# A change to a kernel

A Trainium2 kernel in raw Bass. Each change is traced through the code before it is run; then its result is given, and at the end why.

## The inputs

From the reference program:

~~~python
kernel_name = 'mk_conv_seq_d2_conv_nchw64_685f7f'
~~~

The reference program's inputs, by name, type and shape:

~~~text
x: float32 [32, 64, 56, 56]
L0_conv_W2: float32 [8, 8, 36]
L0_conv_b2: float32 [64]
L0_conv_W3: float32 [8, 8, 120]
L0_conv_b3: float32 [64]
L0_conv_beta2: float32 [1, 64, 1, 1]
L0_conv_beta3: float32 [1, 64, 1, 1]
L1_conv_w_inside: float32 [64, 64, 1, 1]
L1_conv_gamma1: float32 [64]
L1_conv_beta1: float32 [64]
L1_conv_mean1: float32 [64]
L1_conv_var1: float32 [64]
L1_conv_w_dw: float32 [64, 1, 3, 3]
L1_conv_gamma2: float32 [64]
L1_conv_beta2: float32 [64]
L1_conv_mean2: float32 [64]
L1_conv_var2: float32 [64]
~~~

## The kernel

This version passes the check below. Parts that the changes do not touch are left out, as marked.

~~~python
from contextlib import ExitStack
import numpy as np
import concourse.bass as bass
import concourse.mybir as mybir
F32 = mybir.dt.float32
F32R = mybir.dt.float32r
ALU = mybir.AluOpType
ACT = mybir.ActivationFunctionType
AX = mybir.AxisListType
C, H, W = 64, 56, 56
HW = H * W
G, CPG = 8, 8
EPS = 1e-5
NCH = 7
# ... lines 15 to 21 stand in the diff
GROUPS = [range(a, b) for a, b in ((0, 4), (4, 8), (8, 12), (12, 16), (16, 19), (19, 22), (22, 25))]
# ... lines 23 to 33 stand in the diff
    return next(b for b, r in enumerate(BATCHES) if t in r)
class Fill:
    def __init__(self, kind, n, i, j, first, last):
        self.kind, self.n, self.i, self.j, self.first, self.last = kind, n, i, j, first, last
        tiles = BATCHES[i] if kind == "g" else GROUPS[i]
        width = {"g": 1, "o": 2, "z": 4}[kind]
        tiles = [t for t in tiles if kind != "z" or t not in POOLED]
        if kind == "z" and i == POOLED_IN:
# ... lines 42 to 58 stand in the diff
    pe, dve, pool = [], [], []
    end_s, end_m, end_nm, end_a, end_r, end_p2, group_end, t_fill = {}, {}, {}, {}, {}, {}, {}, {}
    end_add, summed, image_end = {}, {}, {}
    tp = ta = td = tg = 0.0
    n_s = n_m = n_nm = n_r = n_ev = n_a = 0
    cur, at, mode = None, 0, 0
    cols = {"S": 128, "g": 128, "o": 64, "z": 32}
    def units_at(f, after):
        t, h = f.units[after][0]
        return end_add.get((f.n, POOLED[-1], f.j), inf) + LAT if t == SUM else 0.0
    while n_a < 2 * total or main or cur is not None or n_ev < len(fills) or adds or conv:
        t_s = inf
        if n_s < NP * total:
            before = n_s - 2 if mode == 128 else n_s - 1
            t_s = max(tp, end_m.get(before, -inf if before < 0 else inf) + LAT)
        t_op, pick = inf, None
        if cur is not None:
            t_op = max(tp, units_at(fills[cur], at))
        else:
            k = len(fills)
            free = -inf if k < 2 else cleared.get(k - 2, inf) + LAT
            s_now = n_s // NP
            if pre and pre[0].last < s_now:
                pick = pre
            elif main and max(end_p2.get(main[0].first, inf) + LAT, free) <= tp:
                pick = main
            elif pre and pre[0].first < s_now:
                pick = pre
            elif main:
                pick = main
            if pick:
                f = pick[0]
                t_op = max(tp, free, 0 if f.kind == "g" else max(end_p2.get(f.first, inf) + LAT, units_at(f, 0)))
        best_p = min(t_s, t_op)
        t_a = inf
        if n_a < 2 * total:
            s, part = divmod(n_a, 2)
            if n_a == 0:
                t_a = max(ta, end_nm.get(0, inf) + LAT)
            elif n_a == 2 * total - 1:
                t_a = max(ta, end_r.get(total - 1, inf) + LAT)
            elif part == 1:
                t_a = max(ta, end_nm.get(s + 1, inf) + LAT)
            else:
                t_a = max(ta, end_r.get(s - 1, inf) + LAT)
        cv = []
        if n_m < NP * total and n_m // NP == n_nm:
# ... lines 106 to 115 stand in the diff
        if n_r < total:
            cv.append((max(td, end_a.get(n_r, inf) + LAT), 1, "r"))
        if n_ev < len(fills) and n_ev in ended:
            cv.append((max(td, t_fill[n_ev] + LAT), 1.5, "ev"))
# ... lines 120 to 131 stand in the diff
        now = min(best_p, t_a, best_v[0], best_g[0])
# ... lines 133 to 139 stand in the diff
                end_p2[total - 1] = ta
            elif n_a % 2:
                end_a[n_a // 2 + 1] = ta
            else:
                end_p2[n_a // 2 - 1] = ta
            n_a += 1
        elif best_p == now:
            kind = "S" if t_s <= t_op else fills[cur].kind if cur is not None else pick[0].kind
            turn = 0 if cols[kind] == mode else 200 if kind == "S" else 140
# ... lines 149 to 155 stand in the diff
            else:
                if cur is None:
                    fills.append(pick.pop(0))
                    cur, at = len(fills) - 1, 0
                f = fills[cur]
                pe.append(("op", cur, at))
                tp = t_op + (224 if kind == "g" else 658) + turn
                t_fill[cur] = tp + 160
                at += 1
                if at == len(f.units):
                    ended[cur] = (n_s - 1) // NP
                    if f.kind == "z" and f.j == 1:
                        group_end[f.n, f.i] = tp + 160
                    if f.kind == "z" and f.i == POOLED_IN:
                        summed[f.n, f.j] = tp + 160
                    cur = None
        elif best_v[0] == now:
            t, _, what = best_v
            if what == "M":
                a, b = PIECES[n_m % NP]
                td = end_m[n_m] = t + 408 * (b - a) + 155
                dve.append(("M", n_m))
                n_m += 1
            elif what == "nm":
                td = end_nm[n_nm] = t + 150
                dve.append(("nm", n_nm))
                n_nm += 1
            elif what == "r":
                td = end_r[n_r] = t + 160
                dve.append(("r", n_r))
                n_r += 1
            else:
                td = cleared[n_ev] = t + 560
                f = fills[n_ev]
                if f.kind == "z" and f.i == len(GROUPS) - 1 and f.j == 1:
                    image_end[f.n] = td
                dve.append(("ev", n_ev))
                n_ev += 1
# ... lines 194 to 203 stand in the diff
                pool.append(("conv", n, step))
    return pe, dve, pool, fills, ended, max(tp, ta, td, tg)
def build(nc, a, out, n_img):
    x = a["x"].rearrange("n c h w -> n c (h w)")
    yd = nc.dram_tensor("yd", (n_img, C, HW), F32, kind="Internal").ap()
    hld = nc.dram_tensor("hld", (n_img, 2, 32, HW), F32, kind="Internal").ap()
    layer0(nc, a, x, yd, hld, n_img)
    attention(nc, a, yd, hld, out.rearrange("n c h w -> n c (h w)"), n_img)
def layer0(nc, a, x, yd, hld, n_img):
    ctx = ExitStack()
    with ctx:
        def sb(name, shape, dt=F32):
            return ctx.enter_context(nc.sbuf_tensor("l0_" + name, shape, dt))
        def sem(name):
            return ctx.enter_context(nc.semaphore("l0_" + name))
        X2 = [sb(f"X2{i}", [128, HW]) for i in range(NX)]
        YO = [sb(f"YO{i}", [128, HW]) for i in range(2)]
        TH = sb("TH", [128, HW // 4])
        HO = [sb(f"HO{i}", [128, HW // 4], F32R) for i in range(2)]
        LO = [sb(f"LO{i}", [128, HW // 4], F32R) for i in range(2)]
        XH = [sb(f"XH{i}", [128, CH], F32R) for i in range(2)]
        XX = [sb(f"XX{i}", [128, CH], F32R) for i in range(4)]
        P2 = [sb(f"P2{i}", [128, 2, CH]) for i in range(3)]
        XB = [sb(f"XB{i}", [128, 4, CH]) for i in range(3)]
        U = [sb(f"U{i}", [128, 4, CH]) for i in range(3)]
        self_ = sb("self", [128, 3, 128])
        sel = sb("sel", [128, 3, 128], F32R)
        R = sb("R", [128, 32])
        vec = sb("vec", [128, 2])
        Mm = sb("Mm", [128, 128])
        W3 = sb("W3", [128, 2, 128])
        W2 = sb("W2", [128, 2, 128])
        W1 = sb("W1", [128, 2, 128])
        WT = sb("WT", [128, 2, 128])
        be3 = sb("be3", [128, 2, 128])
        be2 = sb("be2", [128, 2, 128])
        bias = sb("bias", [128, 4])
        bt = sb("bt", [128, 3])
        SEL = ctx.enter_context(nc.psum_tensor("l0_SEL", [128, 2, 2, 512], F32))
        TY = [ctx.enter_context(nc.psum_tensor(f"l0_TY{i}", [128, 512], F32)) for i in range(4)]
        s_c = sem("c")
        s_ld = [sem(f"ld{i}") for i in range(NX)]
# ... lines 246 to 253 left out
        p_y = sem("py")
# ... lines 255 to 259 left out
        NU = NCH * n_img
# ... lines 261 to 264 left out
        def cols(u):
            return slice((u % NCH) * CH, (u % NCH + 1) * CH)
        block = ctx.enter_context(nc.Block())
        @block.sync
        def _(e):
            for dst, src in ((self_[:, :, :], a["sel"]), (Mm[:, :], a["Mm"]), (W3[:, :, :], a["W3"]),
                             (W2[:, :, :], a["W2"]), (W1[:, :, :], a["W1"]),
                             (R[:, :], a["R"]), (vec[:, :], a["vec"]), (bias[:, :], a["bias"])):
                e.dma_start(dst, src).then_inc(s_c, 16)
            for t, src in ((be3, a["be3"]), (be2, a["be2"])):
                for k in range(2):
                    e.dma_start(t[64 * k:64 * k + 64, :, :].rearrange("p m c -> p (m c)"),
                                src[k].partition_broadcast(64)).then_inc(s_c, 16)
# ... lines 278 to 283 left out
            def split_out(n):
                e.wait_ge(g_h, 2 * n + 2)
                for part, t in enumerate((HO[n % 2], LO[n % 2])):
                    for j in range(4):
                        w = slice(HW // 4 * j, HW // 4 * (j + 1))
                        e.dma_start(hld[n, part, :, w], t[32 * j:32 * j + 32, :].bitcast(F32)).then_inc(s_hl[n % 2], 16)
            for n in range(min(NX, n_img)):
                load(n)
            for n in range(n_img):
# ... lines 293 to 295 left out
                for j in range(4):
                    w = slice(HW // 4 * j, HW // 4 * (j + 1))
# ... lines 298 to 302 left out
                if n + NX < n_img:
# ... lines 304 to 306 left out
            split_out(n_img - 1)
            for n in range(max(0, n_img - 2), n_img):
# ... lines 309 to 311 left out
        def _(e):
            def masked(u):
# ... lines 314 to 318 left out
                e.tensor_scalar(XH[u % 2][:, :], X2[n % NX][:, cols(u)], vec[:, 1:2], 0.0, ALU.mult, ALU.add)\
# ... lines 320 to 335 left out
            for u in range(NU):
# ... lines 337 to 339 left out
                n, r = divmod(u - 12, NCH)
                if r == 0 and n >= 0:
                    split(n)
            for n in range(max(0, (NU - 1 - 12) // NCH + 1), n_img):
                split(n)
        @block.scalar
        def _(e):
            for u in range(NU):
# ... lines 348 to 350 left out
                e.activation(P2[u % 3][:, :, :], SEL[:, (3 * u) % 2, :, 0:CH], ACT.Square, bias=vec[:, 0:1])\
# ... lines 352 to 358 left out
        def _(e):
            k = [0]
            def link(ins):
                ins.then_inc(v_w, 1)
# ... lines 363 to 366 left out
            link(e.tensor_tensor(W3[:, :, :], W3[:, :, :], be3[:, :, :], ALU.mult))
            link(e.tensor_scalar(W3[:, :, :], W3[:, :, :], 0.1, None, ALU.mult))
            link(e.tensor_tensor(W2[:, :, :], W2[:, :, :], be2[:, :, :], ALU.mult))
            link(e.tensor_tensor(W3[:, :, :], W3[:, :, :], W2[:, :, :], ALU.add))
            link(e.tensor_tensor(W3[:, :, :], W3[:, :, :], W1[:, :, :], ALU.add))
            link(e.tensor_tensor(bt[:, 0:1], bias[:, 2:3], bias[:, 3:4], ALU.mult))
            link(e.tensor_scalar(bt[:, 1:2], bt[:, 0:1], 0.1, None, ALU.mult))
            link(e.tensor_tensor(bt[:, 2:3], bias[:, 0:1], bias[:, 1:2], ALU.mult))
            link(e.tensor_tensor(bt[:, 0:1], bt[:, 1:2], bt[:, 2:3], ALU.add))
# ... lines 376 to 379 left out
            def outer(u, j):
# ... lines 381 to 384 left out
                e.tensor_tensor(U[u % 3][:, j, :], TY[t_use(u, j) % 4][:, 0:CH], XB[u % 3][:, j, :], ALU.mult)\
                 .then_inc(v_t, 1)
            def close(u):
# ... lines 388 to 392 left out
                e.tensor_scalar(YO[n % 2][:, cols(u)], TY[y_use(u) % 4][:, 0:CH], bt[:, 0:1], None, ALU.add)\
# ... lines 394 to 401 left out
        def _(e):
            def select(u, s):
# ... lines 404 to 406 left out
                if i >= 2:
                    e.wait_ge(a_s, i - 1)
                for h in range(2):
                    r = slice(64 * h, 64 * h + 64)
                    ins = e.matmul(SEL[:, i % 2, h, 0:CH], sel[r, s, :], XX[u % 4][r, :], start=True, stop=True)
                ins.then_inc(p_sel, 1)
            def products(u, h):
                if h == 0:
                    e.wait_ge(a_s, 3 * u + 1)
                k = t_use(u, 2 * h + 1)
                if k >= 4:
                    e.wait_ge(v_t, k - 3)
                for j in range(2):
                    r = slice(64 * j, 64 * j + 64)
                    ins = e.matmul(TY[t_use(u, 2 * h + j) % 4][:, 0:CH], WT[r, h, :], P2[u % 3][r, h, :],
                                   start=True, stop=True)
                ins.then_inc(p_t, 1)
            def sums(u):
                e.wait_ge(v_t, max(t_use(u, 3) + 1, y_use(u) - 3))
                for m in range(4):
                    ins = e.matmul(TY[y_use(u) % 4][32 * m:32 * m + 32, 0:CH], R[:, :], U[u % 3][:, m, :],
                                   start=True, stop=True)
                ins.then_inc(p_y, 1)
            e.wait_ge(v_wt, 1)
            e.matmul(TY[0][:, 0:256], Mm[:, :], W3[:, :, :].rearrange("p m c -> p (m c)"), start=True, stop=True)\
             .then_inc(p_w, 1)
            for s in range(3):
                select(0, s)
            e.wait_ge(v_wt, 2)
            for u in range(NU):
                ahead = u + 1 < NU
                if ahead:
                    select(u + 1, 0)
                products(u, 0)
                if ahead:
                    select(u + 1, 1)
                products(u, 1)
                if ahead:
                    select(u + 1, 2)
                if u >= 1:
                    sums(u - 1)
# ... lines 448 to 454 stand in the diff
        def sb(name, shape, dt=F32):
            return ctx.enter_context(nc.sbuf_tensor("at_" + name, shape, dt))
        def sem(name):
# ... lines 458 to 464 stand in the diff
        ZACC = sb("ZACC", [128, 2, QC])
        OUTB = sb("OUTB", [128, HW // 2])
        CIN = sb("CIN", [128, 30, 58])
        ZB = sb("ZB", [128, 30, 56])
        ZP = sb("ZP", [128, HW])
        ZC = sb("ZC", [98, 32])
        MX = sb("MX", [128, 4, NP])
# ... lines 472 to 478 stand in the diff
        bq = sb("bq", [128, 5])
        w9 = sb("w9", [128, 9])
        PS = ctx.enter_context(nc.psum_tensor("at_S", [128, 2, 3, 512], F32))
        AV = [ctx.enter_context(nc.psum_tensor(f"at_AV{i}", [128, 512], F32)) for i in range(2)]
        att = nc.dram_tensor("att", (2, C, HW), F32, kind="Internal").ap()
        zd = nc.dram_tensor("zd", (2, HW), F32, kind="Internal").ap()
        rzd = nc.dram_tensor("rzd", (2, HW), F32, kind="Internal").ap()
# ... lines 486 to 491 stand in the diff
        s_rz = sem("rz")
        s_ep = sem("ep")
        s_out = sem("out")
        g_ms = sem("gms")
        g_w = sem("gw")
        g_done = sem("gdone")
        g_add = sem("gadd")
        a_sq = sem("asq")
        v_w = sem("vw")
        v_wt = sem("vwt")
        v_ms = sem("vms")
        v_nm = sem("vnm")
        v_fin = sem("vfin")
        v_m = sem("vm")
        v_r = sem("vr")
        v_ev = sem("vev")
        v_rc = sem("vrc")
        pe_s = sem("pes")
        pe_f = sem("pef")
        a_p1 = sem("ap1")
        a_p2 = sem("ap2")
        block = ctx.enter_context(nc.Block())
        def added(n, t, h):
            return 2 * (len(POOLED) * n + POOLED.index(t)) + h + 1
        def ready_at(n):
            return ended[index["z", n, len(GROUPS) - 1, 1]]
        @block.sync
        def _(e):
# ... lines 520 to 538 stand in the diff
                    e.wait_ge(pe_f, index["g", (k - 2) // 4, (k - 2) % 4, 0] + 1)
                r = BATCHES[b]
                lo, hi = 128 * r[0], min(128 * (r[-1] + 1), HW)
                e.dma_start(YT[k % 2][0:64, 0:hi - lo], yd[n, :, lo:hi]).then_inc(s_yt[k % 2], 16)
            def acc_out(n, kind, i):
                e.wait_ge(v_ev, index[kind, n, len(GROUPS) - 1, i] + 1)
                if kind == "o":
                    for h in range(2):
                        q = 2 * i + h
                        e.dma_start(att[n % 2, :, QC * q:QC * q + QC], ACC[64 * h:64 * h + 64, i, :])\
                         .then_inc(s_acc, 16)
                else:
                    for j in range(4):
                        q = 4 * i + j
                        e.dma_start(zd[n % 2, QC * q:QC * q + QC].rearrange("(o q) -> o q", o=1),
                                    ZACC[32 * j:32 * j + 1, i, :]).then_inc(s_acc, 16)
            def z_in(n):
                e.wait_ge(s_acc, 256 * (n + 1))
                e.dma_start(ZC[:, :], zd[n % 2].rearrange("(p f) -> p f", f=32)).then_inc(s_zc, 16)
            def z_out(n):
                if n >= 1:
                    e.wait_ge(g_done, n)
                    e.wait_ge(s_out, 32 * n)
                halves = [(slice(64 * h, 64 * h + 64), *((0, 29, 1) if h == 0 else (27, 56, 0)), h) for h in range(2)]
                for p, r0, r1, d0, h in halves:
                    e.dma_start(CIN[p, d0:d0 + 29, 1:57],
                                att[n % 2, :, W * r0:W * r1].rearrange("c (r w) -> c r w", w=W)).then_inc(s_ep, 16)
                    e.dma_start(OUTB[p, :], yd[n, :, HW // 2 * h:HW // 2 * (h + 1)]).then_inc(s_ep, 16)
                e.wait_ge(v_rc, n + 1)
                e.dma_start(rzd[n % 2].rearrange("(p f) -> p f", f=32), ZC[:, :]).then_inc(s_rz, 16)
                e.wait_ge(s_rz, 16 * (n + 1))
                for p, r0, r1, d0, h in halves:
                    e.dma_start(ZB[p, d0:d0 + 29, :].rearrange("p r w -> p (r w)"),
                                rzd[n % 2, W * r0:W * r1].partition_broadcast(64)).then_inc(s_ep, 16)
            def store(n):
                if n < n_img - 1:
                    e.wait_ge(g_done, n + 1)
                else:
                    e.wait_ge(v_fin, 1)
                for h in range(2):
                    e.dma_start(out[n, :, HW // 2 * h:HW // 2 * (h + 1)], OUTB[64 * h:64 * h + 64, :])\
# ... lines 580 to 589 stand in the diff
                for kind, m in (("o", 4), ("z", 2)):
                    for i in range(m):
                        todo.append((ended[index[kind, n, len(GROUPS) - 1, i]] + 1, acc_out, (n, kind, i)))
                r = ready_at(n)
                todo.append((r + 1.5, z_in, (n,)))
                todo.append((r + 4, z_out, (n,)))
                todo.append((r + 15, store, (n,)))
            for _, f, args in sorted(todo, key=lambda v: v[0]):
                f(*args)
# ... lines 599 to 606 stand in the diff
            def link(ins):
                ins.then_inc(g_w, 1)
                k[0] += 1
# ... lines 610 to 617 stand in the diff
                if t == POOLED[0]:
                    if n:
                        e.wait_ge(pe_f, index["z", n - 1, POOLED_IN, h] + 1)
                    e.tensor_copy(z, v).then_inc(g_add, 1)
                else:
                    e.wait_ge(g_add, added(n, t, h) - 2)
                    e.tensor_tensor(z, z, v, ALU.add).then_inc(g_add, 1)
            def convolve(n, step):
                v, part = divmod(step - 2, 2)
                i, j = divmod(v, 3)
                if step == 0:
                    e.wait_ge(s_ep, 96 * (n + 1))
                    link(e.tensor_tensor(CIN[:, :, 1:57], CIN[:, :, 1:57], ZB[:, :, :], ALU.mult))
                elif step == 1:
                    link(e.tensor_scalar(OUTB[:, :], OUTB[:, :], 1.0, bq[:, 4:5], ALU.mult, ALU.add))
                elif part == 0:
                    link(e.tensor_scalar(T3, CIN[:, i:i + 28, j:j + 56], w9[:, v:v + 1], 0.0, ALU.mult, ALU.add))
                elif v < 8:
                    link(e.tensor_tensor(O3, O3, T3, ALU.add))
                else:
                    e.tensor_tensor(O3, O3, T3, ALU.add).then_inc(g_done, 1)
# ... lines 639 to 645 stand in the diff
        def _(e):
            e.wait_ge(v_w, 2)
# ... lines 648 to 664 stand in the diff
                if s >= 1:
                    second(s - 1)
        @block.vector
        def _(e):
            k = [0]
            def link(ins):
                ins.then_inc(v_w, 1)
                k[0] += 1
                e.wait_ge(v_w, k[0])
            for i in range(2):
                e.memset(YT[i][64:65, :], 1.0).then_inc(v_ms, 1)
            e.wait_ge(s_c, 16 * 4)
            link(e.tensor_scalar(bn1[:, 3, :], bn1[:, 3, :], EPS, None, ALU.add))
            link(e.tensor_scalar(bn2[:, 3:4], bn2[:, 3:4], EPS, None, ALU.add))
            e.wait_ge(a_sq, 2)
            link(e.reciprocal(bn1[:, 3, :], bn1[:, 3, :]))
            link(e.tensor_tensor(bn1[:, 0, :], bn1[:, 0, :], bn1[:, 3, :], ALU.mult))
            link(e.tensor_tensor(bn1[:, 2, :], bn1[:, 2, :], bn1[:, 0, :], ALU.mult))
            link(e.tensor_tensor(WG[0:64, :], bn1[0:64, 4, :], bn1[0:64, 0, :], ALU.mult))
            link(e.tensor_tensor(WG[64:65, :], bn1[64:65, 1, :], bn1[64:65, 2, :], ALU.subtract))
            link(e.reciprocal(bq[:, 0:1], bn2[:, 3:4]))
            link(e.tensor_tensor(bq[:, 1:2], bn2[:, 0:1], bq[:, 0:1], ALU.mult))
            link(e.tensor_tensor(bq[:, 2:3], bn2[:, 2:3], bq[:, 1:2], ALU.mult))
            link(e.tensor_tensor(bq[:, 4:5], bn2[:, 1:2], bq[:, 2:3], ALU.subtract))
            e.tensor_scalar(w9[:, :], w9[:, :], bq[:, 1:2], float(W) / float(H), ALU.mult, ALU.mult)\
# ... lines 690 to 721 stand in the diff
            def finish(n):
                O3 = OUTB[:, :].rearrange("p (r w) -> p r w", w=W)
                e.wait_ge(s_ep, 96 * (n + 1))
                link(e.tensor_tensor(CIN[:, :, 1:57], CIN[:, :, 1:57], ZB[:, :, :], ALU.mult))
                link(e.tensor_scalar(OUTB[:, :], OUTB[:, :], bq[:, 4:5], None, ALU.add))
                for v in range(9):
                    i, j = divmod(v, 3)
                    ins = e.scalar_tensor_tensor(out=O3, in0=CIN[:, i:i + 28, j:j + 56], scalar=w9[:, v:v + 1],
                                                 in1=O3, op0=ALU.mult, op1=ALU.add)
                    if v < 8:
                        link(ins)
                ins.then_inc(v_fin, 1)
            def evacuate(f):
                fl, src = fills[f], AV[f % 2]
# ... lines 736 to 747 stand in the diff
                        if fl.n >= 1:
                            e.wait_ge(s_acc, 256 * fl.n)
                        ins = e.tensor_copy(v, src[:, 0:QC])
                    else:
                        ins = e.tensor_tensor(v, src[:, 0:QC], v, ALU.add)
                else:
                    v = ZACC[:, fl.j, :]
                    if fl.i == 0:
                        if fl.n >= 1:
                            e.wait_ge(s_acc, 256 * fl.n)
                        ins = e.tensor_copy(v, src[:, 0:QC])
                    else:
                        ins = e.tensor_tensor(v, src[:, 0:QC], v, ALU.add)
                ins.then_inc(v_ev, 1)
            acts = {"M": piece, "nm": negmax, "r": recip, "ev": evacuate}
            for n in range(n_img):
                late = dve_order.index(("ev", index["z", n, len(GROUPS) - 1, 1])) + 14
                dve_order.insert(late, ("rc", n))
            acts["rc"] = shares
            for what, *args in dve_order:
                acts[what](*args)
            finish(n_img - 1)
        @block.tensor
# ... lines 771 to 795 stand in the diff
                    if f >= 2:
                        e.wait_ge(v_ev, f - 1)
                    if fl.kind == "g":
                        if fl.n == 0 and fl.i == 0:
                            e.wait_ge(v_wt, 1)
# ... lines 801 to 826 stand in the diff
                    scores(f)
                else:
                    unit(f, i)
def tables():
    pairs = [(i, j) for i in range(8) for j in range(i, 8) if i // 4 == j // 4]
    one = len(pairs) + 8
    sel = np.zeros((128, 3, 128), np.float32)
    vec = np.zeros((128, 2), np.float32)
    red = np.zeros((128, 32), np.float32)
    mm = np.zeros((128, 128), np.float32)
    for gl in range(4):
        b = 32 * gl
        for r, (i, j) in enumerate(pairs):
            mm[b + r, b + r] = 1.0 if i == j else 0.5
            if i != j:
                for v in (i, j):
                    mm[b + r, b + pairs.index((v, v))] = -0.5
        for v in range(8):
            mm[b + len(pairs) + v, b + len(pairs) + v] = 0.5
            mm[b + len(pairs) + v, b + pairs.index((v, v))] = -0.5
            mm[b + len(pairs) + v, b + one] = -0.5
        mm[b + one, b + one] = 1.0
        vec[b + len(pairs):b + one + 1, 0] = 1.0
        for h in range(2):
            for part in range(2):
                c = 64 * h + 32 * part + 8 * gl
                for r, form in enumerate(pairs + [(v,) for v in range(8)]):
                    for v in form:
                        sel[c + v, 0, b + r] = 1.0
                for o in range(8):
                    for i in range(8):
                        sel[c + i, 1 + gl // 2, 64 * (gl % 2) + 8 * o + i] = 1.0
    for h in range(2):
        vec[64 * h + 32:64 * h + 64, 1] = 1.0
    for gg in range(2):
        for o in range(8):
            red[64 * gg + 8 * o:64 * gg + 8 * o + 8, 8 * gg + o] = 1.0
    return sel, vec, red, mm, pairs
def lay_out(inputs):
    f = np.float32
    sel, rowc, red, mm, pairs = tables()
# ... lines 868 to 871 left out
    for g in range(8):
        h, gl = divmod(g, 4)
        for o in range(8):
            col = 64 * (gl % 2) + 8 * o
            for c, (i, j, k) in enumerate(t3):
                out_, pair = (i, (j, k)) if (j, k) in pairs else (k, (i, j))
                w3[32 * gl + pairs.index(pair), h, col + out_] = W3[g, o, c]
            for c, (i, j) in enumerate(t2):
# ... lines 880 to 886 left out
    bias = np.stack([gapped(inputs["L0_conv_b2"]), gapped(beta2), gapped(inputs["L0_conv_b3"]), gapped(beta3)], 1)
# ... lines 888 to 891 left out
    return {
        "x": np.asarray(inputs["x"]),
        "sel": sel, "vec": rowc, "R": red, "Mm": mm, "W3": w3, "W2": w2, "W1": w1,
        "be3": rows(beta3), "be2": rows(beta2), "bias": bias,
# ... lines 896 to 899 left out
def program(nc, arrays):
    a = {}
    for name, v in arrays.items():
        a[name] = nc.dram_tensor(f"in_{name}", v.shape, mybir.dt.from_np(v.dtype), kind="ExternalInput").ap()
    n_img = arrays["x"].shape[0]
    out = nc.dram_tensor("out_0", (n_img, C, H, W), F32, kind="ExternalOutput").ap()
    build(nc, a, out, n_img)
# ... lines 907 to 914 left out
~~~

## The check

Each version is built for the chip and then run in the instruction-level simulator with its race detector on. The run must end, and the outputs must be finite and agree with the reference within bounds. A version can fail by a data race, a semaphore race, a deadlock, NaN or inf, wrong values, a read of memory that it has not written, or a refusal by the build. The simulator fills memory that was never written with NaN and refuses most reads of bytes that still belong to an earlier tile.

## Change 1, to the kernel above

~~~diff
--- before.py
+++ after.py
@@ -15,7 +15,8 @@
 NX = 4
 CH = HW // NCH
 NT = 25
-KEYS = [128] * 24 + [64]
+HALF_KEYS = 24
+PAIR = 2 * NT - 1
 QC = 392
 PIECES = ((0, 3), (3, 6), (6, 8))
 NP = len(PIECES)
@@ -23,11 +24,18 @@
 BATCHES = [range(0, 7), range(7, 13), range(13, 19), range(19, 25)]
 RING = 10
 HALF = 1536
-POOL_OF = (1, 2, 2, 2, 1, 1, 0)
-POOLED = [t for r, m in zip(GROUPS, POOL_OF) for t in r[:m]]
+POOL_OF = (2, 2, 2, 2, 2, 2, 0)
+POOLED = [t for g, (r, m) in enumerate(zip(GROUPS, POOL_OF)) for t in (r[:m] if g else r[1:1 + m])]
 POOLED_IN = 5
 LAT = 60
 SUM = -1
+def base(n):
+    return PAIR * (n // 2) + (NT - 1) * (n % 2)
+def keys_of(n, t):
+    return t if n % 2 == 0 else t - 1 if t else HALF_KEYS
+def tiles_of(s):
+    p, r = divmod(s, PAIR)
+    return ([(2 * p, r)] if r < NT else []) + ([(2 * p + 1, r - NT + 1)] if r >= NT - 1 else [])
 def group_of(t):
     return next(g for g, r in enumerate(GROUPS) if t in r)
 def batch_of(t):
@@ -42,17 +50,17 @@
             tiles.append(SUM)
         self.units = [[(t, h) for h in range(width)] for t in tiles]
 def plan(n_img):
-    total = NT * n_img
+    total = PAIR * n_img // 2
     pre, main = [], []
     for n in range(n_img):
         for b, r in enumerate(BATCHES):
-            f = NT * (n - 1) + 8 + 4 * b
+            f = base(n) - NT + 8 + 4 * b
             pre.append(Fill("g", n, b, 0, f if n else -1, f + 3 if n else -1))
         for g, r in enumerate(GROUPS):
-            first = NT * n + r[-1]
+            first = base(n) + r[-1]
             main += [Fill("o", n, g, p, first, 0) for p in range(4)]
             main += [Fill("z", n, g, i, first, 0) for i in range(2)]
-    adds = [(NT * n + t, h) for n in range(n_img) for t in POOLED for h in range(2)]
+    adds = [(n, t, h) for n in range(n_img) for t in POOLED for h in range(2)]
     conv = [(n, step) for n in range(n_img - 1) for step in range(20)]
     inf = float("inf")
     fills, ended, cleared = [], {}, {}
@@ -106,10 +114,10 @@
             s = n_m // NP
             free = -inf
             if s >= RING:
-                m, u = divmod(s - RING, NT)
-                free = group_end.get((m, group_of(u)), inf) + LAT
-                if u in POOLED:
-                    free = max(free, end_add.get((m, u, 1), inf) + LAT)
+                for m, u in tiles_of(s - RING):
+                    free = max(free, group_end.get((m, group_of(u)), inf) + LAT)
+                    if u in POOLED:
+                        free = max(free, end_add.get((m, u, 1), inf) + LAT)
             cv.append((max(td, end_s.get(n_m, inf) + LAT, free), 2, "M"))
         elif n_nm < total:
             cv.append((max(td, end_m[NP * n_nm + NP - 1] + LAT), 0, "nm"))
@@ -120,12 +128,11 @@
         best_v = min(cv) if cv else (inf, 9, "")
         cg = []
         if adds:
-            s, h = adds[0]
-            n, t = divmod(s, NT)
+            n, t, h = adds[0]
             free = -inf
             if t == POOLED[0] and n:
                 free = summed.get((n - 1, h), inf) + LAT
-            cg.append((max(tg, end_p2.get(s, inf) + LAT, free), 0, "add"))
+            cg.append((max(tg, end_p2.get(base(n) + t, inf) + LAT, free), 0, "add"))
         if conv:
             cg.append((max(tg, image_end.get(conv[0][0], inf) + 25000), 1, "conv"))
         best_g = min(cg) if cg else (inf, 9, "")
@@ -133,7 +140,7 @@
         if now == inf:
             raise ValueError("the plan is stuck")
         if t_a == now:
-            ta = t_a + (2910 if n_a % 2 or n_a == 0 else 2900)
+            ta = t_a + (2810 if n_a % 2 or n_a == 0 else 2893)
             if n_a == 0:
                 end_a[0] = ta
             elif n_a == 2 * total - 1:
@@ -149,7 +156,7 @@
             mode = cols[kind]
             if kind == "S":
                 a, b = PIECES[n_s % NP]
-                tp = t_s + 178 * (b - a) + turn
+                tp = t_s + 178 * (b - a) * len(tiles_of(n_s // NP)) + turn
                 end_s[n_s] = tp + 160
                 pe.append(("S", n_s, 0))
                 n_s += 1
@@ -194,10 +201,9 @@
         else:
             t, _, what = best_g
             if what == "add":
-                s, h = adds.pop(0)
-                n, t_ = divmod(s, NT)
+                n, t_, h = adds.pop(0)
                 tg = end_add[n, t_, h] = t + (1700 if t_ == POOLED[0] else 3600)
-                pool.append(("add", s, h))
+                pool.append(("add", (n, t_), h))
             else:
                 n, step = conv.pop(0)
                 tg = t + (3600 if step == 0 or step % 2 and step > 1 else 1620)
@@ -448,7 +454,7 @@
             sums(NU - 1)
 def attention(nc, a, yd, hld, out, n_img):
     pe_order, dve_order, pool_order, fills, ended, _ = plan(n_img)
-    total = NT * n_img
+    total = PAIR * n_img // 2
     index = {(f.kind, f.n, f.i, f.j): k for k, f in enumerate(fills)}
     ctx = ExitStack()
     with ctx:
@@ -458,7 +464,8 @@
             return ctx.enter_context(nc.semaphore("at_" + name))
         ring = sb("ring", [128, RING, HW])
         THM = [sb(f"THM{i}", [128, HW], F32R) for i in range(2)]
-        THS = sb("THS", [128, HW], F32R)
+        THS = sb("THS", [128, 2 * HALF], F32R)
+        THL = sb("THL", [128, 2, 128], F32R)
         YT = [sb(f"YT{i}", [65, 896]) for i in range(2)]
         GT = [sb(f"GT{i}", [128, NT, C]) for i in range(2)]
         ACC = sb("ACC", [128, 4, QC])
@@ -472,7 +479,7 @@
         NM = sb("NM", [128, 4])
         ZS = sb("ZS", [128, 4])
         RZ = sb("RZ", [128, 4])
-        ones = sb("ones", [128, 32])
+        ones = sb("ones", [128, 3, 32])
         WG = sb("WG", [65, C])
         bn1 = sb("bn1", [65, 5, C])
         bn2 = sb("bn2", [128, 5])
@@ -486,6 +493,7 @@
         s_c = sem("c")
         s_thm = [sem(f"thm{i}") for i in range(2)]
         s_ths = [sem(f"ths{i}") for i in range(2)]
+        s_thl = sem("thl")
         s_yt = [sem(f"yt{i}") for i in range(2)]
         s_acc = sem("acc")
         s_zc = sem("zc")
@@ -520,19 +528,26 @@
             for dst, src in ((bn1[:, 0:4, :].rearrange("p a c -> p (a c)"), a["bn1"].partition_broadcast(65)),
                              (bn1[0:64, 4, :], a["wg"]), (bn2[:, 0:4], a["bn2"]), (w9[:, :], a["w9"])):
                 e.dma_start(dst, src).then_inc(s_c, 16)
-            e.wait_ge(g_ms, 3)
+            e.wait_ge(g_ms, 8)
             def thm(n):
                 if n >= 2:
-                    e.wait_ge(pe_s, NP * NT * (n - 1))
+                    e.wait_ge(pe_s, NP * (base(n - 2) + NT))
                 for blk in range(4):
                     e.dma_start(THM[n % 2][32 * blk:32 * blk + 32, :].bitcast(F32), hld[n, blk % 2]).then_inc(s_thm[n % 2], 16)
             def ths(n, h):
-                lo, hi = (0, HALF) if h == 0 else (HALF, HW)
+                lo, hi = (0, HALF) if h == 0 else (HALF, 2 * HALF)
                 if n >= 1:
-                    e.wait_ge(pe_s, NP * (NT * (n - 1) + (12 if h == 0 else NT)))
+                    e.wait_ge(pe_s, NP * (base(n - 1) + (n - 1) % 2 + (12 if h == 0 else 24)))
                 for blk in range(4):
                     e.dma_start(THS[32 * blk:32 * blk + 32, lo:hi].bitcast(F32), hld[n, blk // 2, :, lo:hi])\
                      .then_inc(s_ths[h], 16)
+            def thl(n):
+                if n >= 2:
+                    e.wait_ge(pe_s, NP * (PAIR * (n // 2 - 1) + NT))
+                i = n % 2
+                for blk in range(4):
+                    e.dma_start(THL[32 * blk:32 * blk + 32, i, 64 * i:64 * i + 64].bitcast(F32),
+                                hld[n, blk // 2, :, 2 * HALF:]).then_inc(s_thl, 16)
             def yt(n, b):
                 k = 4 * n + b
                 if k >= 2:
@@ -580,10 +595,11 @@
                      .then_inc(s_out, 16)
             todo = []
             for n in range(n_img):
-                f = NT * n
-                todo.append((f - NT + 0.2 if n >= 1 else -9, thm, (n,)))
-                todo.append((f - NT + 13 if n >= 1 else -8, ths, (n, 0)))
-                todo.append((f + 0.1 if n >= 1 else -7, ths, (n, 1)))
+                f = base(n)
+                todo.append((f - NT + 1.2 if n >= 1 else -9, thm, (n,)))
+                todo.append((f - NT + 14 if n >= 1 else -8, ths, (n, 0)))
+                todo.append((f - NT + 15 if n >= 2 else -6.5, thl, (n,)))
+                todo.append((f + 1.1 if n >= 1 else -7, ths, (n, 1)))
                 for b in range(4):
                     k = index["g", n, b, 0]
                     todo.append((ended[k] - 5 + 0.01 * b if n >= 1 else -6 + 0.1 * b, yt, (n, b)))
@@ -599,8 +615,15 @@
             e.wait_ge(s_out, 32 * n_img)
         @block.gpsimd
         def _(e):
-            for t in (ones,):
-                e.memset(t[:, :], 1.0).then_inc(g_ms, 1)
+            e.memset(ones[:, 0, :], 1.0).then_inc(g_ms, 1)
+            e.memset(ones[:, 1:3, :], 0.0).then_inc(g_ms, 1)
+            e.wait_ge(g_ms, 2)
+            for i in range(2):
+                used, rest = (slice(64 * i, 64 * i + 64), slice(64 - 64 * i, 128 - 64 * i))
+                e.memset(ones[used, 1 + i, :], 1.0).then_inc(g_ms, 1)
+                e.memset(GT[i][rest, HALF_KEYS, :], 0.0).then_inc(g_ms, 1)
+                e.wait_ge(g_ms, 4 + 2 * i)
+            e.memset(THL[:, :, :].bitcast(F32), 0.0).then_inc(g_ms, 1)
             e.memset(CIN[:, :, :], 0.0).then_inc(g_ms, 1)
             e.memset(ZB[:, :, :], 0.0).then_inc(g_ms, 1)
             k = [0]
@@ -610,8 +633,8 @@
                 e.wait_ge(g_w, k[0])
             O3 = OUTB[:, :].rearrange("p (r w) -> p r w", w=W)
             T3 = ZB[:, 1:29, :]
-            def add(s, h):
-                n, t = divmod(s, NT)
+            def add(n, t, h):
+                s = base(n) + t
                 v = ring[:, s % RING, HW // 2 * h:HW // 2 * (h + 1)]
                 z = ZP[:, HW // 2 * h:HW // 2 * (h + 1)]
                 e.wait_ge(a_p2, s + 1)
@@ -639,7 +662,7 @@
             e.wait_ge(v_wt, 1)
             for what, n, i in pool_order:
                 if what == "add":
-                    add(n, i)
+                    add(*n, i)
                 else:
                     convolve(n, i)
         @block.scalar
@@ -648,17 +671,17 @@
             e.activation(bn1[:, 3, :], bn1[:, 3, :], ACT.Sqrt).then_inc(a_sq, 1)
             e.activation(bn2[:, 3:4], bn2[:, 3:4], ACT.Sqrt).then_inc(a_sq, 1)
             def first(s):
-                k, i = KEYS[s % NT], s % 4
+                i = s % 4
                 e.wait_ge(v_nm, s + 1)
                 if s >= 4:
                     e.wait_ge(v_r, s - 3)
-                v = ring[0:k, s % RING, :]
-                e.activation(v, v, ACT.Exp, bias=NM[0:k, i:i + 1], accum_out=ZS[0:k, i:i + 1]).then_inc(a_p1, 1)
+                v = ring[:, s % RING, :]
+                e.activation(v, v, ACT.Exp, bias=NM[:, i:i + 1], accum_out=ZS[:, i:i + 1]).then_inc(a_p1, 1)
             def second(s):
-                k, i = KEYS[s % NT], s % 4
+                i = s % 4
                 e.wait_ge(v_r, s + 1)
-                v = ring[0:k, s % RING, :]
-                e.activation(v, v, ACT.Exp, scale=RZ[0:k, i:i + 1]).then_inc(a_p2, 1)
+                v = ring[:, s % RING, :]
+                e.activation(v, v, ACT.Exp, scale=RZ[:, i:i + 1]).then_inc(a_p2, 1)
             for s in range(total + 1):
                 if s < total:
                     first(s)
@@ -690,32 +713,32 @@
              .then_inc(v_wt, 1)
             def piece(k):
                 s, c = divmod(k, NP)
-                r, i = KEYS[s % NT], s % 4
+                i = s % 4
                 a_, b = PIECES[c]
                 e.wait_ge(pe_s, k + 1)
                 if s >= RING and c == 0:
-                    m, u = divmod(s - RING, NT)
-                    e.wait_ge(pe_f, index["z", m, group_of(u), 1] + 1)
-                    if u in POOLED:
-                        e.wait_ge(g_add, added(m, u, 1))
+                    for m, u in tiles_of(s - RING):
+                        e.wait_ge(pe_f, index["z", m, group_of(u), 1] + 1)
+                        if u in POOLED:
+                            e.wait_ge(g_add, added(m, u, 1))
                 if s >= 4 and c == 0:
                     e.wait_ge(v_nm, s - 3)
-                e.tensor_scalar(ring[0:r, s % RING, QC * a_:QC * b].rearrange("p (b w) -> p b w", w=QC),
-                                PS[0:r, k % 2, 0:b - a_, 0:QC], 1.0, None, ALU.mult, ALU.max,
-                                accum_out=MX[0:r, i, c:c + 1]).then_inc(v_m, 1)
+                e.tensor_scalar(ring[:, s % RING, QC * a_:QC * b].rearrange("p (b w) -> p b w", w=QC),
+                                PS[:, k % 2, 0:b - a_, 0:QC], 1.0, None, ALU.mult, ALU.max,
+                                accum_out=MX[:, i, c:c + 1]).then_inc(v_m, 1)
             def negmax(s):
-                r, i = KEYS[s % NT], s % 4
+                i = s % 4
                 e.wait_ge(v_m, NP * (s + 1))
                 if s >= 4:
                     e.wait_ge(a_p1, s - 3)
-                e.tensor_reduce(NM[0:r, i:i + 1], MX[0:r, i, :], axis=AX.X, op=ALU.max, negate=True)\
+                e.tensor_reduce(NM[:, i:i + 1], MX[:, i, :], axis=AX.X, op=ALU.max, negate=True)\
                  .then_inc(v_nm, 1)
             def recip(s):
-                r, i = KEYS[s % NT], s % 4
+                i = s % 4
                 e.wait_ge(a_p1, s + 1)
                 if s >= 4:
                     e.wait_ge(a_p2, s - 3)
-                e.reciprocal(RZ[0:r, i:i + 1], ZS[0:r, i:i + 1]).then_inc(v_r, 1)
+                e.reciprocal(RZ[:, i:i + 1], ZS[:, i:i + 1]).then_inc(v_r, 1)
             def shares(n):
                 e.wait_ge(s_zc, 16 * (n + 1))
                 e.reciprocal(ZC[:, :], ZC[:, :]).then_inc(v_rc, 1)
@@ -736,12 +759,13 @@
                 e.wait_ge(pe_f, f + 1)
                 if fl.kind == "g":
                     r = BATCHES[fl.i]
-                    full = [t for t in r if KEYS[t] == 128]
-                    spans = [(128, full[0], len(full))] + [(KEYS[t], t, 1) for t in r if KEYS[t] != 128]
+                    full = [t for t in r if t != HALF_KEYS]
+                    h = 64 * (fl.n % 2)
+                    spans = [(slice(0, 128), full[0], len(full))] + [(slice(h, h + 64), HALF_KEYS, 1)] * (HALF_KEYS in r)
                     for p, t0, m in spans:
                         o = t0 - r[0]
-                        v = src[0:p, 64 * o:64 * (o + m)].rearrange("p (t c) -> p t c", c=64)
-                        ins = e.tensor_scalar(GT[fl.n % 2][0:p, t0:t0 + m, :], v, 0.0, 6.0, ALU.max, ALU.min)
+                        v = src[p, 64 * o:64 * (o + m)].rearrange("p (t c) -> p t c", c=64)
+                        ins = e.tensor_scalar(GT[fl.n % 2][p, t0:t0 + m, :], v, 0.0, 6.0, ALU.max, ALU.min)
                 elif fl.kind == "o":
                     v = ACC[:, fl.j, :]
                     if fl.i == 0:
@@ -771,25 +795,28 @@
         def _(e):
             def scores(k):
                 s, c = divmod(k, NP)
-                n, t = divmod(s, NT)
-                r = KEYS[t]
-                if t == 0 and c == 0:
-                    e.wait_ge(s_thm[n % 2], 64 * (n // 2 + 1))
-                    e.wait_ge(s_ths[0], 64 * (n + 1))
-                if t == 12 and c == 0:
-                    e.wait_ge(s_ths[1], 64 * (n + 1))
+                of = tiles_of(s)
+                for n, t in of:
+                    if t == 0 and c == 0:
+                        e.wait_ge(s_thm[n % 2], 64 * (n // 2 + 1))
+                    if keys_of(n, t) in (0, 12) and c == 0:
+                        e.wait_ge(s_ths[keys_of(n, t) // 12], 64 * (n + 1))
+                if len(of) == 2 and c == 0:
+                    e.wait_ge(s_thl, 128 * (of[0][0] // 2 + 1))
                 if k >= 2:
                     e.wait_ge(v_m, k - 1)
                 a_, b = PIECES[c]
                 for j in range(a_, b):
-                    ins = e.matmul(PS[0:r, k % 2, j - a_, 0:QC], THS[:, 128 * t:128 * t + r],
-                                   THM[n % 2][:, QC * j:QC * j + QC], start=True, stop=True)
+                    for i, (n, t) in enumerate(of):
+                        q = 128 * keys_of(n, t)
+                        own = THS[:, q:q + 128] if len(of) == 1 else THL[:, i, :]
+                        ins = e.matmul(PS[:, k % 2, j - a_, 0:QC], own, THM[n % 2][:, QC * j:QC * j + QC],
+                                       start=(i == 0), stop=(i == len(of) - 1))
                 ins.then_inc(pe_s, 1)
             def unit(f, i):
                 fl = fills[f]
                 dst = AV[f % 2]
                 t = fl.units[i][0][0]
-                r = 128 if t == SUM else KEYS[t]
                 if t == SUM:
                     e.wait_ge(g_add, added(fl.n, POOLED[-1], fl.j))
                 if i == 0:
@@ -801,26 +828,29 @@
                         k = 4 * fl.n + fl.i
                         e.wait_ge(s_yt[k % 2], 16 * (k // 2 + 1))
                     else:
-                        e.wait_ge(a_p2, NT * fl.n + GROUPS[fl.i][-1] + 1)
+                        e.wait_ge(a_p2, base(fl.n) + GROUPS[fl.i][-1] + 1)
                         e.wait_ge(v_ev, index["g", fl.n, 3, 0] + 1)
-                o = t - BATCHES[fl.i][0] if fl.kind == "g" else 0
-                slot = (NT * fl.n + t) % RING
+                slot = (base(fl.n) + t) % RING
+                part = 0 if t == SUM or keys_of(fl.n, t) != HALF_KEYS else 1 + fl.n % 2
                 for _, j in fl.units[i]:
                     if fl.kind == "g":
-                        ins = e.matmul(dst[0:r, 64 * o:64 * o + 64], YT[(4 * fl.n + fl.i) % 2][:, 128 * o:128 * o + r],
+                        o = t - BATCHES[fl.i][0]
+                        a_, b = (128 * o, 128 * o + 128) if t != HALF_KEYS else (128 * o - 64 * (fl.n % 2), 128 * o + 64)
+                        ins = e.matmul(dst[0:b - a_, 64 * o:64 * o + 64], YT[(4 * fl.n + fl.i) % 2][:, a_:b],
                                        WG[:, :], start=True, stop=True)
                     elif fl.kind == "o":
                         q = QC * (2 * fl.j + j)
-                        ins = e.matmul(dst[64 * j:64 * j + 64, 0:QC], GT[fl.n % 2][0:r, t, :], ring[0:r, slot, q:q + QC],
+                        ins = e.matmul(dst[64 * j:64 * j + 64, 0:QC], GT[fl.n % 2][:, keys_of(fl.n, t), :],
+                                       ring[:, slot, q:q + QC],
                                        start=(t == GROUPS[fl.i][0]), stop=(t == GROUPS[fl.i][-1]))
                     else:
                         q = QC * (4 * fl.j + j)
-                        v = ZP[:, q:q + QC] if t == SUM else ring[0:r, slot, q:q + QC]
-                        ins = e.matmul(dst[32 * j:32 * j + 32, 0:QC], ones[0:r, :], v,
+                        v = ZP[:, q:q + QC] if t == SUM else ring[:, slot, q:q + QC]
+                        ins = e.matmul(dst[32 * j:32 * j + 32, 0:QC], ones[:, part, :], v,
                                        start=(i == 0), stop=(i == len(fl.units) - 1))
                 if i == len(fl.units) - 1:
                     ins.then_inc(pe_f, 1)
-            e.wait_ge(g_ms, 3)
+            e.wait_ge(g_ms, 9)
             e.wait_ge(v_ms, 2)
             for what, f, i in pe_order:
                 if what == "S":
~~~

### Trace

1. Hunks in order.
- Constants: `KEYS` gives way to `HALF_KEYS`, `PAIR`=49; `POOL_OF` and `POOLED` change; `base`, `keys_of`, `tiles_of` are new.
- `plan`: steps counted per pair, `adds` as (n,t,h), ring release over `tiles_of`, new costs.
- Buffers: `THS` cut to 3072 columns, `THL` [128,2,128] added, `ones` [128,3,32], semaphore `s_thl`.
- Sync: `g_ms` 8, waits of `thm`/`ths`, new `thl`, new `todo` keys.
- Pool: nine memsets on `g_ms`, `add(n,t,h)`.
- Scalar and vector: full 128 partitions, `piece` loops over `tiles_of`, `evacuate` "g" spans.
- PE: `scores` accumulates two matmuls on the shared step; `unit` uses `keys_of`, `part`; waits `g_ms` 9.

2. Index map. base(0)=0, base(1)=24, base(2)=49, base(3)=73. `tiles_of(24)` is [(0,24),(1,0)]; `tiles_of(25)` is [(1,1)]; `tiles_of(48)` is [(1,24)]; `tiles_of(49)` is [(2,0)]. Image 1 tile 0 has key index 24, tile t has key t-1. All 25 key tiles of each image occur once. An odd `n_img` would break `PAIR * n_img // 2`; pairing presumes it even.

3. Shared scores. THL column block i holds keys in columns 64i..64i+63 and zeros elsewhere. `start=(i == 0), stop=(i == len(of) - 1)` sums both products into one bank, so rows 0..63 are image 0's keys and 64..127 image 1's. The loop over j closes each bank's group before the next opens. No second `start` clears a partial sum.

4. Are THL bytes all written first? The Pool memset is the seventh `g_ms` increment; sync waits 8 before its DMAs, PE waits 9. DMA source `hld[n, blk // 2, :, 2 * HALF:]` is 64 columns, matching 64. Two images give 8 DMAs ×16 = 128 per pair; PE waits `128 * (of[0][0] // 2 + 1)`, the full count. Reload for n=2 and 3 waits `NP * (PAIR * 0 + NT)`=75, which is the end of step 24. Ordered.

5. Memset counts: ones 1, zeros 2, wait 2, then two per trip: wait 4, wait 6; THL 7, CIN 8, ZB 9. Sync leaves at 8, so can its ZB DMA meet the ninth memset? The ZB DMA sits behind `v_rc`, hence `s_zc`, `s_acc`, `v_ev`, `pe_f`, and PE starts only after `g_ms` 9. That chain orders it. The rewritten `ones` halves follow the wait at 2.

6. THM and THS reuse. `thm(2)` waits 75 (image 0 ends at step 24); `thm(3)` waits 3·(24+25)=147, steps through 48. `ths(1,0)` waits 36, keys 0..11 of image 0. `ths(2,0)` waits 3·(24+1+12)=111: image 1's keys 0..11 are steps 25..36. `ths(2,1)` waits 147. Readers wait at key 0 and 12 through `s_ths[keys_of(n, t) // 12]`. No read crosses a reload.

7. GT half tile. Image 1, batch 3, o=5: columns 640-64..704 of YT, 128 wide; YT holds 0..703. Output rows 64..127 are the half keys, evacuated by `slice(h, h + 64)` with h=64 to GT[1][64:128,24]. The other 64 rows were zeroed (`rest`=0:64 for i=1) and are never overwritten. In the "o" matmul the other image's finite softmax rows meet zeros. For "z", `part`=1+n%2 selects the matching half of ones. Each image gets only its own rows.

8. Pool sums: POOLED is 1,2,4,5,8,9,12,13,16,17,19,20, so no shared tile is ever added. Group 5 still has tile 21 plus SUM, waiting on tile 20. `added` uses len 12 consistently.

9. Ring slot of step 24: step 34 loops over both owners, waiting image 0 group 6 and image 1 group 0. For GT reuse, g of image 2 has first=32: picked at s_now≥33, and S of step 32 complete implies its first `piece` ran, which needed group 6 of image 0. So g follows the last "o" in PE order.

10. Can sync deadlock, now that Pool carries more? Adds cost 2·1.7+22·3.6=82.6 µs, conv 52.2 µs, against about 137 µs per image. `store(0)` (key about 47) blocks sync until conv 0 ends. Writing time as the index of the last finished p2: conv starts near 32; tiles 32,33,36,37,40,41,43,44 take 57.6 µs, then 50 and 51 take 10.6, so it ends about 53 to 54. Vector's rc(1) sits near 53.6 and needs `z_in` after that store. The adds ahead of conv's end reach step 53 at most, whose recip precedes rc(1). `ths(2,1)` (key 50.1) also waits behind the store, but is needed at step 61, whose M needs image 2's group 0, near 55.5. No cycle appears, though the margin is about one step by this estimate.

11. Next image: conv 1 from about 56, ending near 77, rc(2) near 78.6; `ths(3,1)` is needed at step 86. The slack does not shrink.

12. SBUF bytes: ring 125440, THM 25088, THS 12288, THL 1024, YT 7168, GT 12800, ACC 6272, ZACC 3136, OUTB 6272, CIN 6960, ZB 6720, ZP 12544, small ones about 2220: 227932. The Trainium skill gives 224 KiB active, 229376, and about 208 KiB after the descriptor scratch. The earlier version came to 226908 and was built, so the 208 KiB figure does not bind here; padding adds near 130 bytes. At most about 1.3 KB is left.

13. Operand rules: partition starts are 0 or 64, matmul outputs stay at 392 columns in a bank, memsets touch SBUF only, and F32R is bitcast as for THM. NM, ZS, RZ and MX are now written and read on all 128 rows.

14. Weighing: no certain fault was found. The riskiest new access is PE's read of THL on the shared step, closed by `e.wait_ge(s_thl, 128 * (of[0][0] // 2 + 1))` and `e.wait_ge(g_ms, 9)`. The residual doubts are the sync/Pool/vector order in step 10 and the tight SBUF. The forecast is a pass.

Verdict before the run: it passes the check (chance of passing: 80 in 100).

### Result

The version passed the check.

## Why change 1 passed

A near version failed with a data race:

~~~text
RaceCondition: Serialization hazard (Pool instruction with Q7 core 4 writing SBUF partitions 64-79 then Pool instruction with Q7 core 0 writing SBUF partitions 64-79): the earlier instruction is Pool instruction #518 and engine Pool is only synchronized with Pool instructions through #517 when the current instruction issues; two Q7 cores both reading, or both writing, the same 16 SBUF partitions at the same time can corrupt data and hang the Pool engine (seen on trn2 hardware). Make the Pool engine wait for the earlier instruction's completion before it issues the current one.
Earlier instruction:
[cut]
~~~

From that version to this one:

~~~diff
--- before.py
+++ after.py
@@ -25,5 +25,5 @@
 RING = 10
 HALF = 1536
-POOL_OF = (1, 2, 2, 2, 1, 1, 0)
+POOL_OF = (2, 2, 2, 2, 2, 2, 0)
 POOLED = [t for g, (r, m) in enumerate(zip(GROUPS, POOL_OF)) for t in (r[:m] if g else r[1:1 + m])]
 POOLED_IN = 5
@@ -141,5 +141,5 @@
             raise ValueError("the plan is stuck")
         if t_a == now:
-            ta = t_a + (2910 if n_a % 2 or n_a == 0 else 2900)
+            ta = t_a + (2810 if n_a % 2 or n_a == 0 else 2893)
             if n_a == 0:
                 end_a[0] = ta
@@ -529,5 +529,5 @@
                              (bn1[0:64, 4, :], a["wg"]), (bn2[:, 0:4], a["bn2"]), (w9[:, :], a["w9"])):
                 e.dma_start(dst, src).then_inc(s_c, 16)
-            e.wait_ge(g_ms, 10)
+            e.wait_ge(g_ms, 8)
             def thm(n):
                 if n >= 2:
@@ -617,9 +617,11 @@
         def _(e):
             e.memset(ones[:, 0, :], 1.0).then_inc(g_ms, 1)
+            e.memset(ones[:, 1:3, :], 0.0).then_inc(g_ms, 1)
+            e.wait_ge(g_ms, 2)
             for i in range(2):
                 used, rest = (slice(64 * i, 64 * i + 64), slice(64 - 64 * i, 128 - 64 * i))
                 e.memset(ones[used, 1 + i, :], 1.0).then_inc(g_ms, 1)
-                e.memset(ones[rest, 1 + i, :], 0.0).then_inc(g_ms, 1)
                 e.memset(GT[i][rest, HALF_KEYS, :], 0.0).then_inc(g_ms, 1)
+                e.wait_ge(g_ms, 4 + 2 * i)
             e.memset(THL[:, :, :].bitcast(F32), 0.0).then_inc(g_ms, 1)
             e.memset(CIN[:, :, :], 0.0).then_inc(g_ms, 1)
@@ -849,5 +851,5 @@
                 if i == len(fl.units) - 1:
                     ins.then_inc(pe_f, 1)
-            e.wait_ge(g_ms, 10)
+            e.wait_ge(g_ms, 9)
             e.wait_ge(v_ms, 2)
             for what, f, i in pe_order:
~~~

The easiest place to break was the Pool prologue. It mixes memsets over all 128 partitions with memsets that start at partition 64. Q7 cores are counted from the operand's start partition. A full-height memset therefore puts core 4 on partitions 64-79, and one starting at 64 puts core 0 there. The message states the rule: two cores writing the same 16 partitions need a completion wait between them. The Trainium skill's GPSIMD page adds that consecutive Pool instructions are no barrier between cores.

The near version had no wait. The likely pair, since the message was cut, is `e.memset(ones[:, 0, :], 1.0)` followed by `e.memset(ones[rest, 1 + i, :], 0.0)` at i=0, where `rest` is 64:128. That matches core 4 then core 0.

In the passing version `e.wait_ge(g_ms, 2)` completes both full-height memsets before the loop. In each trip one write covers 0:64 and the other 64:128, so they share no partitions. `e.wait_ge(g_ms, 4 + 2 * i)` gives 4 between the trips and 6 before the full-height THL memset, whose core 4 would otherwise follow the start-64 write of `ones` in trip 1. The wait at 2 also orders the zeros before the ones written over them.

On a chip. No chip run of this version is shown, and a pass in the simulator leaves that open.

The trace in hindsight. The forecast was right, but its reasons were only partly the real ones. Step 5 came closest: "The rewritten `ones` halves follow the wait at 2" closes the overwrite. It never asks which Q7 core writes which partitions, and it lists the waits at 4 and 6 without their purpose.

Step 10's "about 137 µs per image" is low by the plan's own costs: 24.5 steps of 2810 + 2893 ns make 139.7 µs.

Step 13 is false twice. In "partition starts are 0 or 64", the `dst[32 * j:32 * j + 32, 0:QC]` outputs start at 0, 32, 64 and 96. In "matmul outputs stay at 392 columns", a seven-tile "g" batch reaches column 448, still under 512.

Steps 10 and 11 rested on estimated timing; the pass settles their deadlock doubt and step 12's space doubt for the checked run.

To carry over. When a change adds Pool memsets that start at a partition other than 0 beside full-height ones, work out which Q7 core covers each 16 partitions and check for a completion wait wherever two different cores meet on the same ones, even when the tensors or bytes differ.
